# A change to a kernel

A Trainium2 kernel in raw Bass. Each change is traced through the code before it is run; then its result is given, and at the end why.

## The inputs

From the reference program:

~~~python
kernel_name = 'mk_lm_tower_d1_tok_ids256_r4_63e016'
~~~

The reference program's inputs, by name, type and shape:

~~~text
x: int32 [8, 512]
L0_tok_E0: float32 [25000, 75]
L0_tok_E1: float32 [25000, 75]
L0_tok_W0: float32 [75, 64]
L0_tok_b0: float32 [64]
L0_tok_W1: float32 [75, 64]
L0_tok_b1: float32 [64]
L0_tok_Wa: float32 [64, 1]
L0_tok_ba: float32 [1]
L0_attn_Q: float32 [8, 32, 64]
L0_attn_K: float32 [8, 32, 64]
L0_attn_VO: float32 [8, 64, 64]
L0_ffn_W1: float32 [64, 256]
L0_ffn_b1: float32 [256]
L0_ffn_Wg: float32 [256, 8]
L0_ffn_bg: float32 [8]
L0_ffn_Wd: float32 [8, 256, 64]
L0_ffn_bd: float32 [8, 64]
~~~

## The kernel

This version passes the check below. Parts that the changes do not touch are left out, as marked.

~~~python
from contextlib import ExitStack
import numpy as np
import concourse.bass as bass
from concourse import mybir
FP32 = mybir.dt.float32
FP32R = mybir.dt.float32r
INT32 = mybir.dt.int32
ALU = mybir.AluOpType
ACT = mybir.ActivationFunctionType
AX = mybir.AxisListType
B, T, C = 8, 512, 64
EMB = 75
H, R = 8, 32
HID, NE = 256, 8
P = 128
J = T // P
HG = P // R
G = H // HG
M = HID // P
NT = H * J
PAIRS = H // 2
PT = 2 * J
GR = 2 * PAIRS
QUAD = NT // GR
LEAD = 4
S_BANKS, ST_BANKS, SH_BANKS = 3, 2, 2
P_BUFS = 2 * QUAD
VOW = 2 * C + 2
EW = C + 1
EPS = 1e-5
EXP_LN = "natural_log_exp_and_others"
GELU = "gelu_and_others"
QO, KO, FO, WCOLS = 0, 256, 512, 768
FIRST, LAST = -19, GR * B + 15
BEFORE = (
    ("x_t", -8), ("vo30", 9), ("vo31", 9), ("y1", 16), ("e0_t", -14), ("e1_t", -14), ("vo00", 3), ("vo01", 3),
    ("x2_t", 12), ("vo10", 5), ("vo11", 5), ("k1", -2), ("vo20", 7), ("vo21", 7))
BEHIND = (
    ("row1", 0), ("row2", 2), ("q0", -8), ("k0", -8), ("y2", 17), ("y3", 18), ("p0", -13), ("p1", -13),
    ("row3", 4), ("row0", -2), ("q1", -4), ("hid0", 13), ("hid1", 13), ("gate", 14), ("y0", 15))
OTHERS = {
    "gather": -18, "logits": -12, "alpha": -11, "blend": -11, "moments0": -10, "power0": -10, "normal0": -9, "xa": -9,
    "moments1": 10, "power1": 10, "normal1": 11, "route": 15, "out": 20}
OTHERS.update({f"{name}{h}": h - 6 for name in ("stackq", "stackk") for h in range(H)})
OTHERS.update({f"{name}{p}": 2 * p + at for name, at in (("parts", -2), ("shift", -2), ("ctx", 2), ("acc", 3)) for p in range(PAIRS)})
OTHERS.update({f"mix{j}": 16 + j for j in range(J)})
OTHERS.update({"ev0": 15, "ev1": 16, "ev2": 17, "ev3": 18})
WHEN = {**dict(BEFORE + BEHIND), **OTHERS}
MOVED = {("stackq4", 0): -1, ("stackq5", 0): -2, ("q1", 0): -4, ("k1", 0): -5}
MOVED.update({("e0_t", 1): -5, ("e1_t", 1): -5, ("p0", 1): -6, ("p1", 1): -6})
MOVED.update({("gather", 1): -8, ("logits", 1): -5, ("alpha", 1): -5, ("blend", 1): -5, ("moments0", 1): 2, ("power0", 1): 2})
MOVED.update({(name, 1): 2 for name in ("normal0", "xa")})
MOVED.update({(name, 1): 2 for name in ("x_t", "q0", "k0")})
MOVED.update({("y0", B - 2): 2, ("y1", B - 2): 2, ("y2", B - 2): 1})
MOVED.update({(f"ev{j}", B - 2): 4 - j for j in range(J)})
MOVED.update({(f"mix{j}", B - 2): 3 for j in range(J)})
MOVED.update({(name, B - 1): -1 for name in ("moments1", "power1", "normal1", "x2_t", "hid0", "hid1", "gate", "route")})
MOVED.update({(name, B - 3): 4 for name in ("y1", "ev1", "mix1", "y2", "ev2", "mix2", "y3", "ev3", "mix3", "out")})
SPARE = {("y2", B - 3): 0, ("y3", B - 3): 1,
         ("y0", B - 2): 0, ("y1", B - 2): 1, ("y2", B - 2): 2, ("y3", B - 2): 3,
         ("y0", B - 1): 4, ("y1", B - 1): 0, ("y2", B - 1): 1, ("y3", B - 1): 2}
ON_POOL = {B - 2: (0, 1, 2), B - 1: ()}
ON_DVE = ((B - 2, 3), (B - 1, 0), (B - 1, 1), (B - 1, 2), (B - 1, 3))
POOL_SUMS = ((B - 1, 0), (B - 1, 2))
BR = 32
def due(s, name):
    return [b for b in range(B) if GR * b + WHEN[name] + MOVED.get((name, b), 0) == s]
def claims(s, table):
    return [(name, b) for name, _ in table for b in due(s, name)]
CLAIMS = [use for s in range(FIRST, LAST) for table in (BEFORE, BEHIND) for use in claims(s, table) if use not in SPARE]
PLACE = {use: n for n, use in enumerate(CLAIMS)}
LINKS = {"alpha": 3, "ln1": 4, "ln2": 4, "gate": 7}
def lm_tower(nc, tokens, emb, emb_WB, wa_row, ba_col, weights, vo, vo_last, fb1, Wg, bg_bd, WdT, out):
    ctx = ExitStack()
    with ctx:
        def sb(name, shape, dt=FP32):
            return ctx.enter_context(nc.sbuf_tensor(name, shape, dt))
        def pb(name):
            return ctx.enter_context(nc.psum_tensor(name, [P, 512], FP32))
        def sem(name):
            return ctx.enter_context(nc.semaphore(name))
        ident = sb("ident", [P, P])
        emb_w = sb("emb_w", [EMB + 1, 2, EW])
        wa = sb("wa", [EMB + 1, C])
        ba = sb("ba", [EMB + 1, 1])
        wa_prod = sb("wa_prod", [EMB + 1, 2, C])
        wa_sum = sb("wa_sum", [EMB + 1, 2])
        w_raw = sb("w_raw", [P, WCOLS])
        w_hi = sb("w_hi", [P, WCOLS], FP32R)
        w_lo = sb("w_lo", [P, WCOLS], FP32R)
        vo_raw = sb("vo_raw", [P, PAIRS, C])
        vo_base = sb("vo_base", [P, PAIRS, C])
        vox = sb("vox", [P, PAIRS, VOW])
        fb1_s = sb("fb1_s", [P, M])
        wg = sb("wg", [P, M, NE])
        bg_bd_s = sb("bg_bd_s", [P, NE + NE * C])
        wd = sb("wd", [P, M, NE * C])
        rank = sb("rank", [P, NE])
        half = sb("half", [P, J])
        idx = sb("idx", [P, B, J], INT32)
        rows = [sb(f"rows{n}", [P, J, 2 * EMB]) for n in range(2)]
        rows_t = sb("rows_t", [EMB + 1, 2, T])
        proj_s = sb("proj_s", [P, J, 2, EW])
        lw = sb("lw", [P, J * 2, C])
        logit = sb("logit", [P, J, 2])
        lmax = sb("lmax", [P, J])
        alpha = sb("alpha", [P, J, 2])
        lsum = sb("lsum", [P, J])
        h_all = sb("h_all", [P, B, J, C])
        stats = [sb(f"stats{n}", [P, J, 6]) for n in range(2)]
        mv = [sb(f"mv{n}", [P, J, 2]) for n in range(2)]
        sq = [sb(f"sq{n}", [P, J, C]) for n in range(2)]
        var = [sb(f"var{n}", [P, J]) for n in range(2)]
        rstd = [sb(f"rstd{n}", [P, J]) for n in range(2)]
        xs = [sb(f"xs{n}", [P, J, 2 * C], FP32R) for n in range(2)]
        xt = [sb(f"xt{n}", [P, T], FP32R) for n in range(2)]
        xa = [sb(f"xa{n}", [P, J, C]) for n in range(2)]
        raw_q = [sb(f"raw_q{g}", [P, 2, T], FP32R) for g in range(G)]
        raw_k = [sb(f"raw_k{g}", [P, 2, T], FP32R) for g in range(G)]
        qst = [sb(f"qst{n}", [3 * R + 2, H, T], FP32R) for n in range(2)]
        kst = [sb(f"kst{n}", [3 * R + 2, H, T], FP32R) for n in range(2)]
        neg_max = sb("neg_max", [P, NT])
        shift_s = [sb(f"shift_s{n}", [P, 2, PT], FP32R) for n in range(2)]
        shift_t = [sb(f"shift_t{n}", [2 * PT, P], FP32R) for n in range(2)]
        prob = sb("prob", [P, P_BUFS, T])
        ctx_s = [sb(f"ctx_s{n}", [P, T]) for n in range(2)]
        rden = sb("rden", [P, 2 * PAIRS, 2, 2])
        z = [sb(f"z{n}", [P, J, 2, C]) for n in range(2)]
        zsum = sb("zsum", [P, J, C])
        h1 = [sb(f"h1{n}", [P, J, C]) for n in range(3)]
        hid = [sb(f"hid{n}", [P, M, T]) for n in range(2)]
        bias = sb("bias", [2 * BR, NE * C], FP32R)
        share = sb("share", [2 * BR, P], FP32R)
        gl = sb("gl", [P, J, NE])
        gmax = sb("gmax", [P, J])
        gd = sb("gd", [P, J, NE])
        ge = sb("ge", [P, J, NE])
        gsum = sb("gsum", [P, J])
        gp = sb("gp", [P, J])
        geq = sb("geq", [P, J, NE])
        gtop = sb("gtop", [P, J])
        coef = [sb(f"coef{n}", [P, J, NE]) for n in range(2)]
        yb = sb("yb", [P, J, NE, C])
        yc = sb("yc", [P, NE, C])
        w7 = sb("w7", [P, J, NE, C])
        res = [sb(f"res{n}", [P, J, C]) for n in range(2)]
        s_ps = [pb(f"s_ps{n}") for n in range(S_BANKS)]
        st_ps = [pb(f"st_ps{n}") for n in range(ST_BANKS)]
        ctx_ps = pb("ctx_ps")
        sh_ps = [pb(f"sh_ps{n}") for n in range(SH_BANKS)]
        def bank(name, b):
            if (name, b) in SPARE:
                return (s_ps + st_ps)[SPARE[name, b]]
            return sh_ps[PLACE[name, b] % SH_BANKS]
        emb_loaded, w_loaded, vo_loaded, late_loaded = sem("emb_loaded"), sem("w_loaded"), sem("vo_loaded"), sem("late_loaded")
        w_split, vox_ready, ident_ready, const_ready = sem("w_split"), sem("vox_ready"), sem("ident_ready"), sem("const_ready")
        ones_ready, minus_ready = sem("ones_ready"), [sem(f"minus_ready{n}") for n in range(2)]
        idx_loaded, idx_rest = sem("idx_loaded"), sem("idx_rest")
        rows_loaded = [[sem(f"rows_loaded{n}{j}") for j in range(J)] for n in range(2)]
        filled = {name: sem(f"filled_{name}") for name, _ in BEFORE + BEHIND}
        emptied = {name: sem(f"emptied_{name}") for name, _ in BEFORE + BEHIND}
        high_ready = {f"{w}{g}": sem(f"high_ready_{w}{g}") for w in "qk" for g in range(G)}
        wa_ready, alpha_in, alpha_exp, alpha_ready = sem("wa_ready"), sem("alpha_in"), sem("alpha_exp"), sem("alpha_ready")
        mixed, h_ready = sem("mixed"), sem("h_ready")
        var_ready = [sem(f"var_ready{n}") for n in range(2)]
        rstd_ready = [sem(f"rstd_ready{n}") for n in range(2)]
        xs_ready = [sem(f"xs_ready{n}") for n in range(2)]
        xa_ready = sem("xa_ready")
        stacked = [sem(f"stacked{h}") for h in range(H)]
        s_done, max_done = sem("s_done"), sem("max_done")
        high_shift, shift_ready = sem("high_shift"), sem("shift_ready")
        shift_stored = [sem(f"shift_stored{p}") for p in range(PAIRS)]
        st_done, p_done, pv_done, ctx_read = sem("st_done"), sem("p_done"), sem("pv_done"), sem("ctx_read")
        rden_ready, zsum_ready, acc_done = sem("rden_ready"), sem("zsum_ready"), sem("acc_done")
        gate_in, gate_exp, coef_ready = sem("gate_in"), sem("gate_exp"), sem("coef_ready")
        res_ready, out_stored = sem("res_ready"), [sem(f"out_stored{n}") for n in range(2)]
        mix_step, tail_step, tail_mixed = sem("mix_step"), sem("tail_step"), sem("tail_mixed")
        bias_ready, pool_step, pool_mixed = sem("bias_ready"), sem("pool_step"), sem("pool_mixed")
        link_sem = {name: sem(f"link_{name}") for name in LINKS}
        STACK = 6 * 16
        block = ctx.enter_context(nc.Block())
        def at_least(eng, sema, value):
            if value > 0:
                eng.wait_ge(sema, value)
        def stack_rows(eng, b, h, dst, src, slot, part):
            r = (h % HG) * R
            eng.dma_start(dst[b % 2][slot * R:(slot + 1) * R, h, :].bitcast(FP32),
                          src[h // HG][r:r + R, part, :].bitcast(FP32)).then_inc(stacked[h], 16)
        def stack_free(eng, b, h):
            at_least(eng, st_done, NT * (b - 2) + PT * (h // 2 + 1))
            at_least(eng, s_done, NT * (b - 1) + J * (h + 1))
        def stack_queries(eng, b, h):
            stack_free(eng, b, h)
            eng.wait_ge(high_ready[f"q{h // HG}"], b + 1)
            stack_rows(eng, b, h, qst, raw_q, 0, 0)
            stack_rows(eng, b, h, qst, raw_q, 2, 0)
            eng.wait_ge(emptied[f"q{h // HG}"], b + 1)
            stack_rows(eng, b, h, qst, raw_q, 1, 1)
        def stack_keys(eng, b, h):
            stack_free(eng, b, h)
            eng.wait_ge(high_ready[f"k{h // HG}"], b + 1)
            stack_rows(eng, b, h, kst, raw_k, 0, 0)
            stack_rows(eng, b, h, kst, raw_k, 1, 0)
            eng.wait_ge(emptied[f"k{h // HG}"], b + 1)
            stack_rows(eng, b, h, kst, raw_k, 2, 1)
        def store_shift(sp, b, p):
            sp.wait_ge(emptied[f"row{p}"], b + 1)
            at_least(sp, st_done, NT * (b - 2) + PT * (p + 1))
            for part in range(2):
                sp.dma_start(qst[b % 2][3 * R + part:3 * R + part + 1, 2 * p:2 * p + 2, :].bitcast(FP32).rearrange("o h (c q) -> o (h c) q", q=P),
                             shift_t[p % 2][part * PT:(part + 1) * PT, :].bitcast(FP32)).then_inc(shift_stored[p], 16)
        def mixed_before(b, j):
            return sum(k in ON_POOL.get(r, range(J)) for r in range(b + 1) for k in range(J if r < b else j))
        def store_out(sp, b):
            if b in ON_POOL:
                sp.wait_ge(res_ready, mixed_before(b, J))
                sp.wait_ge(tail_mixed, sum(row <= b for row, j in ON_DVE if (row, j) not in POOL_SUMS))
                if b == B - 1:
                    sp.wait_ge(pool_mixed, len(POOL_SUMS))
            else:
                sp.wait_ge(res_ready, J * (b + 1))
            sp.dma_start(out[b, :, :].rearrange("(p j) c -> p (j c)", j=J), res[b % 2][:, :, :].rearrange("p j c -> p (j c)")).then_inc(out_stored[b % 2], 16)
# ... lines 223 to 255 left out
        EMB_ALL, W_ALL, VO_ALL, LATE_ALL = 16 * 3, 16 * 2, 16 * 3, 16 * 4
        GP = nc.gpsimd
        def gather(pool, b):
            pool.wait_ge(idx_loaded if b == 0 else idx_rest, 16)
            at_least(pool, filled["e1_t"], b - 1)
            if b == 2:
                pool.wait_ge(stacked[HG], STACK)
            for j in range(J):
                GP.indirect_dma_start(out=rows[b % 2][:, j, :], out_offset=None, in_=emb,
                                      in_offset=bass.IndirectOffsetOnAxis(ap=idx[:, b, j:j + 1], axis=0)
                                      ).then_inc(rows_loaded[b % 2][j], 16)
        def mix_embeddings(eng, b):
            eng.wait_ge(alpha_ready, b + 1)
            ops = GP if b > 1 else nc.vector
            aflat = alpha[:, :, :].rearrange("p j n -> p (j n)").unsqueeze(2).to_broadcast([P, 2 * J, C])
            ops.tensor_tensor(lw[:, :, :], proj_s[:, :, :, 0:C].rearrange("p j n c -> p (j n) c"), aflat, ALU.mult).then_inc(mixed, 1)
            eng.wait_ge(mixed, b + 1)
            w4 = lw[:, :, :].rearrange("p (j n) c -> p j n c", n=2)
            ops.tensor_tensor(h_all[:, b, :, :], w4[:, :, 0, :], w4[:, :, 1, :], ALU.add).then_inc(h_ready, 1)
        def inverse_std(pool, b, n):
            pool.wait_ge(var_ready[n], b + 1)
            GP.tensor_tensor(rstd[n][:, :], var[n][:, :], half[:, :], ALU.pow).then_inc(rstd_ready[n], 1)
        def copy_x(pool, b):
            pool.wait_ge(link_sem["ln1"], LINKS["ln1"] * b + 3)
            at_least(pool, pv_done, NT // 2 * (b - 1))
            GP.tensor_copy(xa[b % 2][:, :, 0:C - 1], sq[0][:, :, 0:C - 1]).then_inc(xa_ready, 1)
        def accumulate_heads(eng, b, p):
# ... lines 283 to 294 left out
            ops.tensor_tensor(h1[b % 3][:, :, :], before, zsum[:, :, :], ALU.add).then_inc(acc_done, 1)
        def mix(pool, b, j):
            if j not in ON_POOL.get(b, range(J)):
                return
            pool.wait_ge(emptied[f"y{j}"], b + 1)
# ... lines 300 to 315 left out
        def sum_experts(pool, b, j):
            k = POOL_SUMS.index((b, j))
            y = w7[:, j, :, :]
            pool.wait_ge(tail_step, sum(1 if use in POOL_SUMS else 4 for use in ON_DVE[:ON_DVE.index((b, j))]) + 1)
            GP.tensor_tensor(y[:, 0:4, :], y[:, 0:4, :], y[:, 4:8, :], ALU.add).then_inc(pool_step, 1)
            pool.wait_ge(pool_step, 3 * k + 1)
            GP.tensor_tensor(y[:, 0:2, :], y[:, 0:2, :], y[:, 2:4, :], ALU.add).then_inc(pool_step, 1)
            pool.wait_ge(pool_step, 3 * k + 2)
            GP.tensor_tensor(y[:, 0, :], y[:, 0, :], y[:, 1, :], ALU.add).then_inc(pool_step, 1)
            pool.wait_ge(pool_step, 3 * k + 3)
            GP.tensor_tensor(res[b % 2][:, j, :], y[:, 0, :], h1[b % 3][:, j, :], ALU.add).then_inc(pool_mixed, 1)
        @block.gpsimd
        def _(pool):
# ... lines 329 to 337 left out
            for s in range(FIRST, LAST):
                for b in due(s, "power1"):
                    inverse_std(pool, b, 1)
                for j in range(J):
                    for b in due(s, f"mix{j}"):
                        if b == B - 2 and j == 0:
                            pool.wait_ge(xs_ready[1], B)
                        mix(pool, b, j)
                if B - 1 in due(s, "route"):
                    for b, j in POOL_SUMS:
                        sum_experts(pool, b, j)
# ... lines 349 to 361 left out
        AC = nc.scalar
        def exp_probs(act, b, t):
            act.wait_ge(st_done, NT * b + t + 1)
            at_least(act, pv_done, NT // 2 * b + t // 2 - P_BUFS // 2 + 1)
            AC.activation(prob[:, t % P_BUFS, :], st_ps[t % ST_BANKS][:, :], ACT.Exp, scale=-1.0).then_inc(p_done, 1)
        def rows_out(act, b, n):
            act.wait_ge(filled[f"e{n}_t"], b + 1)
            at_least(act, filled[f"p{n}"], b)
            AC.activation(rows_t[0:EMB, n, :], bank(f"e{n}_t", b)[0:EMB, :], ACT.Copy).then_inc(emptied[f"e{n}_t"], 1)
        def proj_out(act, b, n):
            act.wait_ge(filled[f"p{n}"], b + 1)
            at_least(act, mixed, b)
            AC.activation(proj_s[:, :, n, :], bank(f"p{n}", b)[:, 0:J * EW].rearrange("p (j c) -> p j c", c=EW), ACT.Copy).then_inc(emptied[f"p{n}"], 1)
        def alpha_weights(act, b):
            act.wait_ge(alpha_in, b + 1)
            AC.activation(alpha[:, :, :], logit[:, :, :], ACT.Exp).then_inc(alpha_exp, 1)
        def x_out(act, b, n):
            name = ("x_t", "x2_t")[n]
            act.wait_ge(filled[name], b + 1)
            if n == 0:
                at_least(act, filled["k1"], b)
            else:
                at_least(act, filled["hid1"], b)
            AC.activation(xt[n][:, :], bank(name, b)[:, :], ACT.Copy).then_inc(emptied[name], 1)
        def split_high(act, b, g, which):
            name = f"{which}{g}"
            raw, scale = (raw_q, -1.0 / C ** 0.5) if which == "q" else (raw_k, 1.0)
            act.wait_ge(filled[name], b + 1)
            for h in range(g * HG, (g + 1) * HG):
                at_least(act, stacked[h], STACK * b)
            AC.activation(raw[g][:, 0, :], bank(name, b)[:, :], ACT.Copy, scale=scale).then_inc(high_ready[name], 1)
        def row_out(act, b, p):
            act.wait_ge(filled[f"row{p}"], b + 1)
            if p >= 2:
                act.wait_ge(shift_stored[p - 2], 32 * (b + 1))
            else:
                at_least(act, shift_stored[p + 2], 32 * b)
            AC.activation(shift_t[p % 2][:, :], bank(f"row{p}", b)[0:2 * PT, 0:P], ACT.Copy).then_inc(emptied[f"row{p}"], 1)
        def ctx_out(act, b, p):
            act.wait_ge(pv_done, NT // 2 * b + J * (p + 1))
            if p >= 2:
                act.wait_ge(filled[f"vo{p - 2}1"], b + 1)
            else:
                at_least(act, filled[f"vo{p + 2}1"], b)
            AC.activation(ctx_s[p % 2][:, :], ctx_ps[:, :], ACT.Copy).then_inc(ctx_read, 1)
        def gelu(act, b, m):
            act.wait_ge(filled[f"hid{m}"], b + 1)
            at_least(act, filled["y3"], b - 1)
            AC.activation(hid[b % 2][:, m, :], bank(f"hid{m}", b)[:, :], ACT.Gelu, bias=fb1_s[:, m:m + 1]).then_inc(emptied[f"hid{m}"], 1)
        def copy_experts(act, b, j):
            act.wait_ge(filled[f"y{j}"], b + 1)
            act.wait_ge(res_ready, mixed_before(b - 1, j + 1))
            AC.activation(yb[:, j, :, :].rearrange("p e c -> p (e c)"), bank(f"y{j}", b)[:, :], ACT.Copy).then_inc(emptied[f"y{j}"], 1)
        def gate_weights(act, b):
            act.wait_ge(gate_in, b + 1)
            AC.activation(ge[:, :, :], gd[:, :, :], ACT.Exp).then_inc(gate_exp, 1)
        @block.scalar
        def _(act):
# ... lines 420 to 422 left out
            for s in range(FIRST, LAST):
# ... lines 424 to 428 left out
                for n in range(2):
                    for b in due(s, f"e{n}_t"):
                        if b > 0 or n == 0:
                            rows_out(act, b, n)
                for b in due(s, "x2_t"):
                    if b == B - 1:
                        for j in ON_POOL[B - 2]:
                            copy_experts(act, B - 2, j)
                    x_out(act, b, 1)
                for b in due(s, "k1"):
                    if b > 0:
                        split_high(act, b, 1, "k")
# ... lines 441 to 473 left out
        def links(dve, name, b, before=0):
            count = [before]
            def link(ins):
                count[0] += 1
                ins.then_inc(link_sem[name], 1)
                assert count[0] <= LINKS[name]
            def after():
                dve.wait_ge(link_sem[name], LINKS[name] * b + count[0])
            return link, after
        V = nc.vector
        def wide(small, n):
            return small.unsqueeze(2).to_broadcast([P, J, n])
        def row_max(dve, b, n):
            dve.wait_ge(s_done, NT * b + n + 1)
            V.tensor_reduce(neg_max[:, n:n + 1], s_ps[(NT * b + n) % S_BANKS][:, :], AX.X, ALU.min).then_inc(max_done, 1)
        def logit_offsets(dve, b):
            link, after = links(dve, "alpha", b)
            dve.wait_ge(emptied["p0"], b + 1)
            dve.wait_ge(emptied["p1"], b + 1)
            logits = proj_s[:, :, :, C]
            link(V.tensor_reduce(lmax[:, :], logits, AX.X, ALU.max))
            after()
            at_least(dve, alpha_exp, b)
            V.tensor_tensor(logit[:, :, :], logits, wide(lmax[:, :], 2), ALU.subtract).then_inc(alpha_in, 1)
        def alpha_norm(dve, b):
            link, after = links(dve, "alpha", b, 1)
            dve.wait_ge(alpha_exp, b + 1)
            link(V.tensor_reduce(lsum[:, :], alpha[:, :, :], AX.X, ALU.add))
            after()
            link(V.reciprocal(lsum[:, :], lsum[:, :]))
            after()
            V.tensor_tensor(alpha[:, :, :], alpha[:, :, :], wide(lsum[:, :], 2), ALU.mult).then_inc(alpha_ready, 1)
        def source(b, n):
            return h_all[:, b, :, :] if n == 0 else h1[b % 3][:, :, :]
# ... lines 508 to 522 left out
        def normalise(dve, b, n):
            link, after = links(dve, f"ln{n + 1}", b, 2)
            dve.wait_ge(rstd_ready[n], b + 1)
            if n == 0:
                at_least(dve, xa_ready, b)
            for j in range(J):
                last = V.tensor_scalar(sq[n][:, j, :], source(b, n)[:, j, :], mv[n][:, j, 0:1], rstd[n][:, j:j + 1], ALU.subtract, ALU.mult)
            link(last)
            after()
            at_least(dve, filled[("x_t", "x2_t")[n]], b)
            link(V.tensor_copy(xs[n][:, :, 0:C], sq[n][:, :, :]))
        def low_part(dve, b, n):
            links(dve, f"ln{n + 1}", b, 4)[1]()
            V.tensor_tensor(xs[n][:, :, C:2 * C], sq[n][:, :, :], xs[n][:, :, 0:C].bitcast(FP32), ALU.subtract).then_inc(xs_ready[n], 1)
        def split_low(dve, b, g, which):
            name = f"{which}{g}"
            raw, scale = (raw_q, -1.0 / C ** 0.5) if which == "q" else (raw_k, 1.0)
            if b == 0 and g == 1:
                dve.wait_ge(filled[name], 1)
                V.tensor_scalar(raw[g][:, 0, :], bank(name, b)[:, :], scale, None, ALU.mult).then_inc(high_ready[name], 1)
            dve.wait_ge(high_ready[name], b + 1)
            V.scalar_tensor_tensor(raw[g][:, 1, :], bank(name, b)[:, :], scale, raw[g][:, 0, :].bitcast(FP32), ALU.mult, ALU.subtract).then_inc(emptied[name], 1)
        def shift_parts(dve, b, p):
            dve.wait_ge(max_done, NT * b + PT * (p + 1))
            if p >= 2:
                dve.wait_ge(filled[f"row{p - 2}"], b + 1)
            else:
                at_least(dve, filled[f"row{p + 2}"], b)
            nm = neg_max[:, PT * p:PT * (p + 1)]
            V.tensor_copy(shift_s[p % 2][:, 0, :], nm).then_inc(high_shift, 1)
            dve.wait_ge(high_shift, PAIRS * b + p + 1)
            V.tensor_tensor(shift_s[p % 2][:, 1, :], nm, shift_s[p % 2][:, 0, :].bitcast(FP32), ALU.subtract).then_inc(shift_ready, 1)
        def normalise_heads(dve, b, p, u):
            name = f"vo{p}{u}"
            dve.wait_ge(filled[name], b + 1)
            ps = bank(name, b)[:, 0:2 * VOW].rearrange("p (c w) -> p c w", w=VOW)
            own = rden[:, 2 * p + u, :, :]
            V.reciprocal(own, ps[:, :, 2 * C:2 * C + 2]).then_inc(rden_ready, 1)
            dve.wait_ge(rden_ready, 2 * (PAIRS * b + p) + u + 1)
            at_least(dve, acc_done, PAIRS * b + p - 1)
            V.tensor_tensor(z[p % 2][:, 2 * u:2 * u + 2, :, :], ps[:, :, 0:2 * C].rearrange("p c (h e) -> p c h e", e=C),
                            own.unsqueeze(3).to_broadcast([P, 2, 2, C]), ALU.mult).then_inc(emptied[name], 1)
        def gate_logits(dve, b):
            link, after = links(dve, "gate", b)
            dve.wait_ge(filled["gate"], b + 1)
            ps = bank("gate", b)[:, 0:J * NE].rearrange("p (j e) -> p j e", e=NE)
            V.tensor_tensor(gl[:, :, :], ps, bg_bd_s[:, 0:NE].unsqueeze(1).to_broadcast([P, J, NE]), ALU.add).then_inc(emptied["gate"], 1)
            dve.wait_ge(emptied["gate"], b + 1)
            link(V.tensor_reduce(gmax[:, :], gl[:, :, :], AX.X, ALU.max))
            after()
            V.tensor_tensor(gd[:, :, :], gl[:, :, :], wide(gmax[:, :], NE), ALU.subtract).then_inc(gate_in, 1)
        def rank_tops(dve, b):
            link, after = links(dve, "gate", b, 1)
            dve.wait_ge(gate_in, b + 1)
            link(V.tensor_scalar(geq[:, :, :], gd[:, :, :], 0.0, None, ALU.is_ge))
            after()
            link(V.tensor_tensor(geq[:, :, :], geq[:, :, :], rank[:, :].unsqueeze(1).to_broadcast([P, J, NE]), ALU.mult))
            after()
            link(V.tensor_reduce(gtop[:, :], geq[:, :, :], AX.X, ALU.max))
            after()
            link(V.tensor_tensor(geq[:, :, :], geq[:, :, :], wide(gtop[:, :], NE), ALU.is_equal))
        def route(dve, b):
            link, after = links(dve, "gate", b, 5)
            dve.wait_ge(gate_exp, b + 1)
            link(V.tensor_reduce(gsum[:, :], ge[:, :, :], AX.X, ALU.add))
            after()
            link(V.reciprocal(gp[:, :], gsum[:, :]))
            after()
            at_least(dve, res_ready, J * (b - 1))
            V.tensor_tensor(coef[b % 2][:, :, :], geq[:, :, :], wide(gp[:, :], NE), ALU.mult).then_inc(coef_ready, 1)
        def y_out(dve, b, j):
            dve.wait_ge(filled[f"y{j}"], b + 1)
            at_least(dve, res_ready, J * (b - 1) + j + 1)
            V.tensor_tensor(yb[:, j, :, :].rearrange("p e c -> p (e c)"), bank(f"y{j}", b)[:, :], bg_bd_s[:, NE:], ALU.add).then_inc(emptied[f"y{j}"], 1)
        def bias_rows(dve):
            V.memset(share[:, :].bitcast(FP32), 1.0 / BR).then_inc(bias_ready, 1)
            V.tensor_copy(bias[:, :], bg_bd_s[0:2 * BR, NE:]).then_inc(bias_ready, 1)
            dve.wait_ge(bias_ready, 2)
            low = bias[BR:2 * BR, :]
            V.tensor_tensor(low, bg_bd_s[BR:2 * BR, NE:], low.bitcast(FP32), ALU.subtract).then_inc(bias_ready, 1)
        def scale_experts(dve, b, j):
            steps = sum(1 if use in POOL_SUMS else 4 for use in ON_DVE[:ON_DVE.index((b, j))])
            y = w7[:, j, :, :]
            dve.wait_ge(filled[f"y{j}"], b + 1)
            dve.wait_ge(coef_ready, b + 1)
            dve.wait_ge(out_stored[b % 2], 16 * (b // 2))
            V.tensor_tensor(y, bank(f"y{j}", b)[:, :].rearrange("p (e c) -> p e c", c=C),
                            coef[b % 2][:, j, :].unsqueeze(2).to_broadcast([P, NE, C]), ALU.mult).then_inc(tail_step, 1)
            if (b, j) in POOL_SUMS:
                return
            dve.wait_ge(tail_step, steps + 1)
            V.tensor_tensor(y[:, 0:4, :], y[:, 0:4, :], y[:, 4:8, :], ALU.add).then_inc(tail_step, 1)
            dve.wait_ge(tail_step, steps + 2)
            V.tensor_tensor(y[:, 0:2, :], y[:, 0:2, :], y[:, 2:4, :], ALU.add).then_inc(tail_step, 1)
            dve.wait_ge(tail_step, steps + 3)
            V.tensor_tensor(y[:, 0, :], y[:, 0, :], y[:, 1, :], ALU.add).then_inc(tail_step, 1)
            dve.wait_ge(tail_step, steps + 4)
            V.tensor_tensor(res[b % 2][:, j, :], y[:, 0, :], h1[b % 3][:, j, :], ALU.add).then_inc(tail_mixed, 1)
        def head_values(dve):
            dve.wait_ge(vox_ready, 1)
            dve.wait_ge(vo_loaded, VO_ALL)
            dve.wait_ge(ident_ready, 2)
            for d in range(2):
                rows_ = slice(d * C, (d + 1) * C)
                V.tensor_tensor(vox[rows_, :, d * C:(d + 1) * C], vo_raw[rows_, :, :], vo_base[rows_, :, :], ALU.subtract).then_inc(vox_ready, 1)
                V.tensor_copy(vox[:, :, 2 * C + d:2 * C + d + 1], ident[:, (d + 1) * C - 1:(d + 1) * C].unsqueeze(1).to_broadcast([P, PAIRS, 1])).then_inc(vox_ready, 1)
        @block.vector
        def _(dve):
            for n in range(2):
                V.memset(xa[n][:, :, C - 1:C], 1.0).then_inc(ones_ready, 1)
            V.memset(vox[:, :, :], 0.0).then_inc(vox_ready, 1)
            V.memset(kst[0][3 * R:3 * R + 2, :, :].bitcast(FP32), -1.0).then_inc(minus_ready[0], 1)
            dve.wait_ge(emb_loaded, EMB_ALL)
            V.tensor_tensor(wa_prod[:, :, :], emb_w[:, :, 0:C], wa[:, :].unsqueeze(1).to_broadcast([EMB + 1, 2, C]), ALU.mult).then_inc(wa_ready, 1)
            dve.wait_ge(wa_ready, 1)
            V.tensor_reduce(wa_sum[:, :], wa_prod[:, :, :], AX.X, ALU.add).then_inc(wa_ready, 1)
            dve.wait_ge(wa_ready, 2)
            V.tensor_scalar(emb_w[:, :, C], wa_sum[:, :], ba[:, 0:1], None, ALU.add).then_inc(wa_ready, 1)
            dve.wait_ge(w_loaded, W_ALL)
            V.tensor_copy(w_hi[:, :], w_raw[:, :]).then_inc(w_split, 1)
            dve.wait_ge(w_split, 1)
            V.tensor_tensor(w_lo[:, :], w_raw[:, :], w_hi[:, :].bitcast(FP32), ALU.subtract).then_inc(w_split, 1)
            V.memset(kst[1][3 * R:3 * R + 2, :, :].bitcast(FP32), -1.0).then_inc(minus_ready[1], 1)
            for s in range(FIRST, LAST):
                for q in range(2):
                    b, n = divmod(QUAD * (s + LEAD) - 1 + q, NT)
                    if 0 <= b < B:
                        row_max(dve, b, n)
                    if q == 0:
                        for p in range(PAIRS):
                            for b in due(s, f"parts{p}"):
                                shift_parts(dve, b, p)
                for b in due(s, "ev1"):
                    if b < B - 2:
                        y_out(dve, b, 1)
                for p in range(PAIRS):
                    for u in range(2):
                        for b in due(s, f"vo{p}{u}"):
                            normalise_heads(dve, b, p, u)
                for b in due(s, "k1"):
                    split_low(dve, b, 1, "k")
                if 1 in due(s, "normal0"):
                    normalise(dve, 1, 0)
                for q in range(2, QUAD):
                    b, n = divmod(QUAD * (s + LEAD) - 1 + q, NT)
                    if 0 <= b < B:
                        row_max(dve, b, n)
                for b in due(s, "acc3"):
                    if b == B - 1:
                        accumulate_heads(dve, b, PAIRS - 1)
                for b in due(s, "e1_t"):
                    if b == 0:
                        dve.wait_ge(const_ready, 3)
                        dve.wait_ge(filled["e1_t"], 1)
                        V.tensor_copy(rows_t[0:EMB, 1, :], bank("e1_t", 0)[0:EMB, :]).then_inc(emptied["e1_t"], 1)
                        head_values(dve)
                for b in due(s, "route"):
                    rank_tops(dve, b)
                    route(dve, b)
                    if b == B - 2:
                        bias_rows(dve)
                    if b == B - 1:
                        for j in range(J):
                            scale_experts(dve, b, j)
                for b in due(s, "normal0"):
                    if b != 1:
                        normalise(dve, b, 0)
                    low_part(dve, b, 0)
                for b in due(s, "logits"):
                    logit_offsets(dve, b)
                for b in due(s, "normal1"):
                    normalise(dve, b, 1)
                    low_part(dve, b, 1)
                for b in due(s, "moments1"):
                    moments(dve, b, 1)
                for b in due(s, "alpha"):
                    alpha_norm(dve, b)
                    if b < 2:
                        mix_embeddings(dve, b)
                for b in due(s, "moments0"):
                    moments(dve, b, 0)
                for which in "qk":
                    for b in due(s, f"{which}0"):
                        split_low(dve, b, 0, which)
                for b in due(s, "q1"):
                    split_low(dve, b, 1, "q")
                for b in due(s, "gate"):
                    if b == 0:
                        dve.wait_ge(late_loaded, LATE_ALL)
                        dve.wait_ge(const_ready, 2)
                    if b == B - 1:
                        scale_experts(dve, B - 2, J - 1)
                    gate_logits(dve, b)
                for j in (0, 2, 3):
                    for b in due(s, f"ev{j}"):
                        if b < B - 2:
                            y_out(dve, b, j)
        PE = nc.tensor
        claimed = []
        def claim(pe, name, b):
            if (name, b) in SPARE:
                pe.wait_ge(max_done, NT * B)
                if b == B - 3:
                    return
                pe.wait_ge(p_done, NT * B)
                if b == B - 2 and name in ("y0", "y1"):
                    pe.wait_ge(emptied["y2" if name == "y0" else "y3"], b)
                if b == B - 1 and name != "y0":
                    pe.wait_ge(emptied[f"y{int(name[1]) - 1}"], b)
                return
            n = PLACE[name, b]
            assert len(claimed) == n
            claimed.append((name, b))
            if n >= SH_BANKS:
                prev, prev_b = CLAIMS[n - SH_BANKS]
                pe.wait_ge(emptied[prev], prev_b + 1)
        def scores(pe, b, n):
            h, c = divmod(n, J)
            k = NT * b + n
            if c == 0:
                pe.wait_ge(stacked[h], STACK * (b + 1))
            at_least(pe, max_done, k - S_BANKS + 1)
            PE.matmul(s_ps[k % S_BANKS][:, :], qst[b % 2][0:3 * R, h, c * P:(c + 1) * P], kst[b % 2][0:3 * R, h, :],
                      start=True, stop=True).then_inc(s_done, 1)
        def scores_t(pe, b, t):
            p, c, d = t // PT, (t % PT) // 2, t % 2
            h = 2 * p + d
            if t % PT == 0:
                pe.wait_ge(shift_stored[p], 32 * (b + 1))
            at_least(pe, p_done, NT * b + t - ST_BANKS + 1)
            PE.matmul(st_ps[t % ST_BANKS][:, :], kst[b % 2][:, h, c * P:(c + 1) * P], qst[b % 2][:, h, :],
                      start=True, stop=True).then_inc(st_done, 1)
        def context(pe, b, m):
            p, c = divmod(m, J)
            if m == 0:
                pe.wait_ge(xa_ready, b + 1)
            if c == 0:
                at_least(pe, ctx_read, PAIRS * b + p)
            pe.wait_ge(p_done, NT * b + 2 * m + 2)
            for d in range(2):
                last = PE.matmul(ctx_ps[d * C:(d + 1) * C, :], xa[b % 2][:, c, :], prob[:, (2 * m + d) % P_BUFS, :],
                                 start=(c == 0), stop=(c == J - 1))
            last.then_inc(pv_done, 1)
        def transposes(pe, name, b, pieces, rows_):
            claim(pe, name, b)
            for j, piece in enumerate(pieces):
                last = PE.transpose(bank(name, b)[0:rows_, j * P:(j + 1) * P], piece, ident[:, :])
            last.then_inc(filled[name], 1)
        def keep_warm(times):
            for _ in range(times):
                PE.matmul(ctx_ps[:, 0:P], ident[:, :], ident[:, :], start=True, stop=True)
        def embed_t(pe, b, n):
            name = f"e{n}_t"
            claim(pe, name, b)
            for j in range(J):
                if n == 0:
                    pe.wait_ge(rows_loaded[b % 2][j], 16 * (b // 2 + 1))
                last = PE.transpose(bank(name, b)[0:EMB, j * P:(j + 1) * P], rows[b % 2][:, j, n * EMB:(n + 1) * EMB], ident[:, :])
                if b == 0 and n == 0 and j < J - 1:
                    keep_warm(3)
            last.then_inc(filled[name], 1)
        def embed_proj(pe, b, n):
            name = f"p{n}"
            claim(pe, name, b)
            pe.wait_ge(emptied[f"e{n}_t"], b + 1)
            for j in range(J):
                last = PE.matmul(bank(name, b)[:, j * EW:(j + 1) * EW], rows_t[:, n, j * P:(j + 1) * P], emb_w[:, n, :], start=True, stop=True)
            last.then_inc(filled[name], 1)
        def two_pass(out_ap, o, moving):
            PE.matmul(out_ap, w_hi[:, o:o + P], moving, start=True, stop=False)
            return PE.matmul(out_ap, w_lo[:, o:o + P], moving, start=False, stop=True)
        def project_qk(pe, b, g, which):
            name = f"{which}{g}"
            claim(pe, name, b)
            pe.wait_ge(emptied["x_t"], b + 1)
            two_pass(bank(name, b)[:, :], (QO if which == "q" else KO) + g * P, xt[0][:, :]).then_inc(filled[name], 1)
        def shift_row(pe, b, p):
            pe.wait_ge(shift_ready, PAIRS * b + p + 1)
            transposes(pe, f"row{p}", b, [shift_s[p % 2][:, :, :].bitcast(FP32).rearrange("p a t -> p (a t)")], 2 * PT)
        def project_out(pe, b, p, u):
            name = f"vo{p}{u}"
            claim(pe, name, b)
            pe.wait_ge(ctx_read, PAIRS * b + p + 1)
            for c in range(2):
                q = (2 * u + c) * P
                last = PE.matmul(bank(name, b)[:, c * VOW:(c + 1) * VOW], ctx_s[p % 2][:, q:q + P], vox[:, p, :], start=True, stop=True)
            last.then_inc(filled[name], 1)
        def hidden(pe, b, m):
            name = f"hid{m}"
            claim(pe, name, b)
            pe.wait_ge(emptied["x2_t"], b + 1)
            two_pass(bank(name, b)[:, :], FO + m * P, xt[1][:, :]).then_inc(filled[name], 1)
        def gate(pe, b):
            claim(pe, "gate", b)
            for m in range(M):
                pe.wait_ge(emptied[f"hid{m}"], b + 1)
            for j in range(J):
                for m in range(M):
                    last = PE.matmul(bank("gate", b)[:, j * NE:(j + 1) * NE], hid[b % 2][:, m, j * P:(j + 1) * P], wg[:, m, :],
                                     start=(m == 0), stop=(m == M - 1))
            last.then_inc(filled["gate"], 1)
        def expert_part(pe, b, j, m):
            name = f"y{j}"
            if m == 0:
                claim(pe, name, b)
                if b >= B - 2:
                    pe.wait_ge(bias_ready, 3)
                    PE.matmul(bank(name, b)[:, :], share[:, :], bias[:, :], start=True, stop=False)
            last = PE.matmul(bank(name, b)[:, :], hid[b % 2][:, m, j * P:(j + 1) * P], wd[:, m, :], start=(m == 0 and b < B - 2), stop=(m == M - 1))
            if m == M - 1:
                last.then_inc(filled[name], 1)
        def experts(pe, b, j):
            for m in range(M):
                expert_part(pe, b, j, m)
        def next_layer_in(pe, b, n):
            pe.wait_ge(xs_ready[n], b + 1)
            transposes(pe, ("x_t", "x2_t")[n], b, [xs[n][:, j, :].bitcast(FP32) for j in range(J)], P)
        @block.tensor
        def _(pe):
            pe.wait_ge(ident_ready, 2)
            keep_warm(12)
            for s in range(FIRST, LAST):
                if s == 0:
                    pe.wait_ge(ones_ready, 2)
                    pe.wait_ge(minus_ready[0], 1)
                if s == GR:
                    pe.wait_ge(minus_ready[1], 1)
                for q in range(2):
                    b, n = divmod(QUAD * (s + LEAD) - 1 + q, NT)
                    if 0 <= b < B:
                        scores(pe, b, n)
                    if q == 0 and 0 <= s < GR * B:
                        for t in range(2):
                            scores_t(pe, s // GR, s % GR * QUAD + t)
                for b in due(s, "x_t"):
                    next_layer_in(pe, b, 0)
                for u in range(2):
                    for b in due(s, f"vo3{u}"):
                        if b == B - 1 and u == 0:
                            expert_part(pe, B - 2, 0, 0)
                        project_out(pe, b, 3, u)
                for b in due(s, "y1"):
                    experts(pe, b, 1)
                for n in range(2):
                    for b in due(s, f"e{n}_t"):
                        embed_t(pe, b, n)
                for u in range(2):
                    for b in due(s, f"vo0{u}"):
                        if b == 0 and u == 0:
                            pe.wait_ge(vox_ready, 5)
                        project_out(pe, b, 0, u)
                for b in due(s, "x2_t"):
                    next_layer_in(pe, b, 1)
                    if b == B - 1:
                        expert_part(pe, B - 2, 3, 0)
                for u in range(2):
                    for b in due(s, f"vo1{u}"):
                        project_out(pe, b, 1, u)
                for b in due(s, "k1"):
                    project_qk(pe, b, 1, "k")
                    if b == 0:
                        keep_warm(8)
                for u in range(2):
                    for b in due(s, f"vo2{u}"):
                        project_out(pe, b, 2, u)
                for q in range(2, QUAD):
                    b, n = divmod(QUAD * (s + LEAD) - 1 + q, NT)
                    if 0 <= b < B:
                        scores(pe, b, n)
                if 0 <= s < GR * B:
                    for t in range(2, QUAD):
                        scores_t(pe, s // GR, s % GR * QUAD + t)
                if 1 <= s <= GR * B:
                    for m in range(2):
                        context(pe, (s - 1) // GR, (s - 1) % GR * 2 + m)
                for b in due(s, "row1"):
                    shift_row(pe, b, 1)
                for b in due(s, "row2"):
                    shift_row(pe, b, 2)
                for which in "qk":
                    for b in due(s, f"{which}0"):
                        if b == 0:
                            pe.wait_ge(w_split, 2)
                        project_qk(pe, b, 0, which)
                for b in due(s, "y2"):
                    if b != B - 3:
                        experts(pe, b, 2)
                for b in due(s, "y3"):
                    if b not in (B - 3, B - 2):
                        experts(pe, b, 3)
                for n in range(2):
                    for b in due(s, f"p{n}"):
                        if b == 0 and n == 0:
                            pe.wait_ge(const_ready, 3)
                            pe.wait_ge(wa_ready, 3)
                        embed_proj(pe, b, n)
                        if b == 1 and n == 1:
                            keep_warm(4)
                for p in (3, 0):
                    for b in due(s, f"row{p}"):
                        shift_row(pe, b, p)
                for b in due(s, "q1"):
                    project_qk(pe, b, 1, "q")
                for m in range(M):
                    for b in due(s, f"hid{m}"):
                        hidden(pe, b, m)
                        if b == B - 2 and m == M - 1:
                            experts(pe, B - 3, 2)
                            experts(pe, B - 3, 3)
                        if b == B - 1 and m == M - 1:
                            expert_part(pe, B - 2, 3, 1)
                for b in due(s, "gate"):
                    if b == 0:
                        pe.wait_ge(late_loaded, LATE_ALL)
                    gate(pe, b)
                for b in due(s, "y0"):
                    if b == B - 2:
                        expert_part(pe, b, 0, 1)
                    else:
                        experts(pe, b, 0)
def kernel(x, L0_tok_E0, L0_tok_E1, L0_tok_W0, L0_tok_b0, L0_tok_W1, L0_tok_b1, L0_tok_Wa, L0_tok_ba,
           L0_attn_Q, L0_attn_K, L0_attn_VO, L0_ffn_W1, L0_ffn_b1, L0_ffn_Wg, L0_ffn_bg, L0_ffn_Wd, L0_ffn_bd):
    import concourse.bacc as bacc
    from concourse.bass_utils import run_bass_kernel_spmd
    a = np.ascontiguousarray
    weights = [np.asarray(L0_attn_Q).reshape(H * R, C).T, np.asarray(L0_attn_K).reshape(H * R, C).T, np.asarray(L0_ffn_W1)]
    VO = np.asarray(L0_attn_VO).reshape(PAIRS, 2, C, C)
    arrays = {
        "tokens": a(x),
        "emb": a(np.concatenate([np.asarray(L0_tok_E0), np.asarray(L0_tok_E1)], axis=1)),
        "emb_WB": a(np.stack([np.concatenate([np.asarray(w), np.asarray(b).reshape(1, C)]) for w, b in ((L0_tok_W0, L0_tok_b0), (L0_tok_W1, L0_tok_b1))], axis=1)),
        "wa_row": a(np.asarray(L0_tok_Wa).reshape(1, C)),
        "ba_col": a(np.concatenate([np.zeros((EMB, 1), np.float32), np.asarray(L0_tok_ba).reshape(1, 1)])),
        "weights": a(np.concatenate(weights, axis=1)),
        "vo": a(VO.transpose(1, 2, 0, 3).reshape(2 * C, PAIRS, C)),
        "vo_last": a(VO[:, :, C - 1, :].transpose(1, 0, 2).reshape(2, PAIRS * C)),
        "fb1": a(np.asarray(L0_ffn_b1).reshape(M, P).T),
        "Wg": a(L0_ffn_Wg),
        "bg_bd": a(np.concatenate([np.asarray(L0_ffn_bg).reshape(1, NE), np.asarray(L0_ffn_bd).reshape(1, NE * C)], axis=1)),
        "WdT": a(np.asarray(L0_ffn_Wd).transpose(1, 0, 2).reshape(HID, NE * C)),
    }
    nc = bacc.Bacc("TRN2", target_bir_lowering=False, num_devices=1)
    aps = {n: nc.dram_tensor(n, v.shape, mybir.dt.from_np(v.dtype), kind="ExternalInput").ap() for n, v in arrays.items()}
    out = nc.dram_tensor("out", (B, T, C), FP32, kind="ExternalOutput").ap()
    lm_tower(nc, out=out, **aps)
    r = run_bass_kernel_spmd(nc, [arrays], core_ids=[0])
    return r.results[0]["out"]
~~~

## The check

Each version is built for the chip and then run in the instruction-level simulator with its race detector on. The run must end, and the outputs must be finite and agree with the reference within bounds. A version can fail by a data race, a semaphore race, a deadlock, NaN or inf, wrong values, a read of memory that it has not written, or a refusal by the build. The simulator fills memory that was never written with NaN and refuses most reads of bytes that still belong to an earlier tile.

## Change 1, to the kernel above

~~~diff
--- before.py
+++ after.py
@@ -34,17 +34,17 @@
 FIRST, LAST = -19, GR * B + 15
 BEFORE = (
     ("x_t", -8), ("vo30", 9), ("vo31", 9), ("y1", 16), ("e0_t", -14), ("e1_t", -14), ("vo00", 3), ("vo01", 3),
-    ("x2_t", 12), ("vo10", 5), ("vo11", 5), ("k1", -2), ("vo20", 7), ("vo21", 7))
+    ("x2_t", 12), ("vo10", 5), ("vo11", 5), ("k1", -2), ("y3", 22), ("vo20", 7), ("vo21", 7))
 BEHIND = (
-    ("row1", 0), ("row2", 2), ("q0", -8), ("k0", -8), ("y2", 17), ("y3", 18), ("p0", -13), ("p1", -13),
+    ("row1", 0), ("row2", 2), ("q0", -8), ("k0", -8), ("y2", 17), ("p0", -13), ("p1", -13),
     ("row3", 4), ("row0", -2), ("q1", -4), ("hid0", 13), ("hid1", 13), ("gate", 14), ("y0", 15))
 OTHERS = {
     "gather": -18, "logits": -12, "alpha": -11, "blend": -11, "moments0": -10, "power0": -10, "normal0": -9, "xa": -9,
-    "moments1": 10, "power1": 10, "normal1": 11, "route": 15, "out": 20}
+    "moments1": 10, "power1": 10, "normal1": 11, "route": 15, "out": 24}
 OTHERS.update({f"{name}{h}": h - 6 for name in ("stackq", "stackk") for h in range(H)})
 OTHERS.update({f"{name}{p}": 2 * p + at for name, at in (("parts", -2), ("shift", -2), ("ctx", 2), ("acc", 3)) for p in range(PAIRS)})
-OTHERS.update({f"mix{j}": 16 + j for j in range(J)})
-OTHERS.update({"ev0": 15, "ev1": 16, "ev2": 17, "ev3": 18})
+OTHERS.update({f"mix{j}": 16 + j + j // 3 * 4 for j in range(J)})
+OTHERS.update({"ev0": 15, "ev1": 16, "ev2": 17, "ev3": 22})
 WHEN = {**dict(BEFORE + BEHIND), **OTHERS}
 MOVED = {("stackq4", 0): -1, ("stackq5", 0): -2, ("q1", 0): -4, ("k1", 0): -5}
 MOVED.update({("e0_t", 1): -5, ("e1_t", 1): -5, ("p0", 1): -6, ("p1", 1): -6})
@@ -55,7 +55,8 @@
 MOVED.update({(f"ev{j}", B - 2): 4 - j for j in range(J)})
 MOVED.update({(f"mix{j}", B - 2): 3 for j in range(J)})
 MOVED.update({(name, B - 1): -1 for name in ("moments1", "power1", "normal1", "x2_t", "hid0", "hid1", "gate", "route")})
-MOVED.update({(name, B - 3): 4 for name in ("y1", "ev1", "mix1", "y2", "ev2", "mix2", "y3", "ev3", "mix3", "out")})
+MOVED.update({(name, B - 3): 4 for name in ("y1", "ev1", "mix1", "y2", "ev2", "mix2")})
+MOVED.update({("out", B - 2): -4, ("out", B - 1): -4, ("y3", B - 1): -4})
 SPARE = {("y2", B - 3): 0, ("y3", B - 3): 1,
          ("y0", B - 2): 0, ("y1", B - 2): 1, ("y2", B - 2): 2, ("y3", B - 2): 3,
          ("y0", B - 1): 4, ("y1", B - 1): 0, ("y2", B - 1): 1, ("y3", B - 1): 2}
@@ -661,6 +662,9 @@
                             normalise_heads(dve, b, p, u)
                 for b in due(s, "k1"):
                     split_low(dve, b, 1, "k")
+                for b in due(s, "ev3"):
+                    if b < B - 2:
+                        y_out(dve, b, 3)
                 if 1 in due(s, "normal0"):
                     normalise(dve, 1, 0)
                 for q in range(2, QUAD):
@@ -713,7 +717,7 @@
                     if b == B - 1:
                         scale_experts(dve, B - 2, J - 1)
                     gate_logits(dve, b)
-                for j in (0, 2, 3):
+                for j in (0, 2):
                     for b in due(s, f"ev{j}"):
                         if b < B - 2:
                             y_out(dve, b, j)
@@ -882,6 +886,9 @@
                     project_qk(pe, b, 1, "k")
                     if b == 0:
                         keep_warm(8)
+                for b in due(s, "y3"):
+                    if b not in (B - 3, B - 2):
+                        experts(pe, b, 3)
                 for u in range(2):
                     for b in due(s, f"vo2{u}"):
                         project_out(pe, b, 2, u)
@@ -907,9 +914,6 @@
                 for b in due(s, "y2"):
                     if b != B - 3:
                         experts(pe, b, 2)
-                for b in due(s, "y3"):
-                    if b not in (B - 3, B - 2):
-                        experts(pe, b, 3)
                 for n in range(2):
                     for b in due(s, f"p{n}"):
                         if b == 0 and n == 0:
~~~

### Trace

1. Hunks in order.
 - The tables: `y3` moves from BEHIND at offset 18 to BEFORE at 22, between `k1` and `vo20`. `out` goes 20→24, `mix3` 19→23, `ev3` 18→22. This changes CLAIMS and PLACE, so it changes which `sh_ps` bank each use gets and which `emptied` it waits for.
 - MOVED: B-3 loses its shift of 4 for y3, ev3, mix3 and out. `out` of B-2 and B-1, and `y3` of B-1, get -4.
 - DVE: `y_out(…,3)` moves to just after `split_low` of k1 and leaves the late loop (`yb[:,3]`, `emptied["y3"]`).
 - PE: `experts(pe,b,3)` moves to just after k1 (`hid[b % 2]`, `filled["y3"]`).

2. Steps with GR = 8. Rows 0..4: y3 and ev3 at 22, 30, 38, 46, 54; mix3 at 23..55; out at 24..56. Row 5: y3 and ev3 at 62, mix3 at 63, out at 64, the same as before. Row 6: out 48+24-4 = 68, as before; y3 at 70 is skipped by `b not in (B - 3, B - 2)`. Row 7: y3 56+22-4 = 74 and out 76, both as before. mix3 of row 6 lands at 74 and that of row 7 at 79, past the last step 78; both calls would return anyway, since `ON_POOL` gives (0,1,2) and (). ev3 of rows 6 and 7 is barred on DVE by `b < B - 2`. No work is lost in the printed loops.

3. Does `assert len(claimed) == n` still hold? Residue 6 at s = 22: BEFORE gives k1(3), y3(0); BEHIND gives row0(3), gate(1). PE order is k1 loop, y3 loop, scores, row0, gate. That matches. At s = 54: k1(7), y3(4), row0(7), gate(5), again in order. Row 5 is in SPARE and not in CLAIMS, and its PE call stays behind `hidden(B-2, 1)` at s = 61. Row 7 is SPARE too, so its claim returns early. At residue 2 the old y3 has gone from table and code alike. The assertion holds.

4. New bank neighbours, two banks. Around s = 22: hid0(1), hid1(1), k1(3), y3(0), row0(3), gate(1), vo20(2), vo21(2). y3 waits for `emptied["hid1"]`, row0 for k1, gate for `emptied["y3"]`, vo20 for row0, vo21 for gate. Around s = 18: y2(0), e0(4), e1(4), row2(2), vo00(2), vo01(2), p0, p1; vo00 now waits for e1 and vo01 for row2. At s = 50, with no e's left: vo31, y2, row2, vo00, vo01, so vo00 waits for y2, emptied at ev2 in step 49. Every reuse has a wait with the previous row's count, so two engines cannot meet in one bank through these claims.

5. Can these waits close a circle? PE at s = 22 needs hid1(1) emptied before scores q = 2. That gelu needs `filled["hid1"]` from s = 21 and `filled["y3"]` ≥ 0. The ACT place of the gelu is left out; the old k1 already waited for hid0 at this very point, and the old row0 for hid1 in this step. Nothing printed makes the gelu depend on later PE work.
 DVE at s = 22: row_max q0,q1, parts0, split_low k1, then y_out 3, then row_max q2,q3. PE issues q0,q1, k1 and y3 before q2. So DVE waits only for PE work whose own waits do not need DVE's later entries. row0 needs split_low k1, and gate needs y_out 3; both precede `gate_logits` on DVE. No circle.

6. Is `hid[b % 2]` overwritten before the later y3 reads it? Gelu waits `at_least(act, filled["y3"], b - 1)`. Row 2 at s = 29 needs count 1, given by y3(0) at 22. Row 6 at 61 needs 5, and y3(4) is at 54. Row 7 at 68 needs 6, with y3(5) at 61. y3 remains the last reader of each row: y0, y1, y2 of row 4 are at 47, 48, 49. The Trainium skill's TensorE page says MATMULs start and complete in program order, so the increment on the last one covers the earlier readers. The wait also cannot starve, the steps being earlier.

7. Is the mix order, on which `res_ready` counts depend, kept? Row 0: 16, 17, 18, 23; row 1 mix0: 24. Row 4: 48, 49, 50, 55; row 5: 56, 61, 62, 63; row 6: 67. Order is by row and then j, so counts 1, 2, 3, 4, 5… mean the same mixes. `y_out(b,3)` waits `J * (b - 1) + j + 1` = 4b: at s = 30, b = 1, it needs 4, given by mix3(0) at 23. Row 5 needs 20, complete at 55. So `yb[:, 3]` is not overwritten under its reader. On the other side `mix` waits `emptied[f"y{j}"]` ≥ b+1 before reading it.

8. `coef[b % 2]` now lives to mix3 at 8b+23. `route` of b+2 at 8b+31 waits `res_ready` ≥ J(b+1), which includes that mix. `route` of b+1 also falls in step 8b+23, but writes the other buffer and needs only 4b. For row 7 at s = 70 the count is 24, reached by mix3(5) at 63. Closed.

9. `h1[b % 3]` is read at 8b+23. The next writer is acc0 of b+3 at 8b+27. accumulate_heads and mix are partly left out, so their exact waits are not read here. A wait for every mix of b-3 would still be met by earlier steps, and the Pool order of the two does not change.

10. `res[b % 2]`: store_out waits `res_ready` ≥ J(b+1) at 8b+24, one step after mix3, the old margin. The next writer is mix0(b+2) at 8b+32, later than the store is issued; its wait is among the left-out lines. Could SP, held at step 24, starve the stacks? PE's scores at step s use head about s+4, while stack h is issued at h-6, two steps ahead, and mix3 hangs only on DVE step 22. No cycle appears. Rows 6 and 7: `scale_experts` waits `out_stored[b % 2]` ≥ 48; outs 0, 2, 4 are at 24, 40, 56 and outs 1, 3, 5 at 32, 48, 64, before steps 69 and 70.

11. Spare-bank tail: y1(6) at 66 waits `emptied["y3"]` ≥ 6. ev3(5) at 62 gives it, and it is still the sixth increment. y3(5)'s claim needs `max_done` 256, whose last row_max is q = 0 at s = 60, ahead of PE's s = 61. The `filled["y3"]` order is rows 0..4, then 61, 68, 74. `copy_experts` for row 6 at 67 asks 21..23 of `res_ready`, present since 63. The tail keeps its old timing.

12. Weighing: the change moves y3, its evacuation, mix and store as one group and preserves each counting order. The riskiest access is the PE's late read of `hid[b % 2]` against the gelu two rows on, closed by `at_least(act, filled["y3"], b - 1)`. Next is the changed bank succession, closed by `pe.wait_ge(emptied[prev], prev_b + 1)`. What remains is the unseen ACT, Pool and SP placement. The forecast is a pass.

Verdict before the run: it passes the check (chance of passing: 91 in 100).

### Result

The version passed the check.

## Why change 1 passed

A near version deadlocked:

~~~text
DeadlockException: Deadlock detected!
simulate(): machine quiescent with 13 timeline(s) still parked — deadlock:
  Core 0: DVE waits for PE, PE waits for DVE.
  Core 0: DVE is stuck at I-3822 (TensorTensor, kernel.py:570): filled_gate (Sem148) is 1 and must be >= 2. PE I-5994 (Matmult, kernel.py:822) would add 1, but comes 8 instructions after I-5986, where PE is stuck; 6 more instructions would add to it.
  Core 0: PE is stuck at I-5986 (EventSemaphore, just before kernel.py:822): emptied_y3 (Sem162) is 0 and must be >= 1. DVE I-3828 (TensorTensor, kernel.py:597) would add 1, but comes 3 instructions after I-3822, where DVE is stuck; 5 more instructions would add to it.
[cut]
~~~

From that version to this one:

~~~diff
--- before.py
+++ after.py
@@ -663,4 +663,7 @@
                 for b in due(s, "k1"):
                     split_low(dve, b, 1, "k")
+                for b in due(s, "ev3"):
+                    if b < B - 2:
+                        y_out(dve, b, 3)
                 if 1 in due(s, "normal0"):
                     normalise(dve, 1, 0)
@@ -715,5 +718,5 @@
                         scale_experts(dve, B - 2, J - 1)
                     gate_logits(dve, b)
-                for j in (0, 2, 3):
+                for j in (0, 2):
                     for b in due(s, f"ev{j}"):
                         if b < B - 2:
~~~

The tight spot is step 22. There `CLAIMS` reads k1(3), y3(0), row0(3), gate(1), and `SH_BANKS` is 2, so gate(1) takes the bank y3(0) has just used. `claim` makes PE wait on `pe.wait_ge(emptied[prev], prev_b + 1)`, that is `emptied["y3"]` ≥ 1.

The one increment that can meet this is `y_out(dve, 0, 3)` on DVE. In the passing version it is issued after `split_low` of k1, before `gate_logits(dve, 1)`, whose wait needs `filled["gate"]` ≥ 2. PE issues y3(0) before gate(1), so neither wait needs later work of the other engine.

The near version left j = 3 in the late loop, behind `gate_logits`. Its message shows this cycle: DVE I-3822 holds at filled_gate 1 of 2, PE I-5986 holds at emptied_y3 0 of 1, and I-3828, which would free the bank, comes 3 instructions after I-3822. The two hunks move exactly that call.

The deciding rule comes from the code: a bank's evacuation must stand on its queue ahead of any wait for the bank's next user. The longer lives of `hid`, `yb` and `coef` are closed by `at_least(act, filled["y3"], b - 1)` and the `res_ready` counts in `y_out` and `route`.

On a chip. No chip run of this version is shown, and a pass in the simulator leaves that open.

The trace in hindsight. The forecast was right. Step 5 decided it, with the bank order of step 4: row0 and gate need `split_low` of k1 and `y_out` 3, and "both precede `gate_logits` on DVE". The near version's message shows the second of these the wrong way round: `y_out` 3 behind `gate_logits`.

Step 11 is false in one number: "asks 21..23 of `res_ready`, present since 63". Row 5 mixes at 56, 61, 62 and 63, so count 23 is there at step 62; step 63 brings 24. The finding is untouched. Step 5 also misorders DVE's start of step 22: `shift_parts` runs under `if q == 0`, between the row maxima of q0 and q1 and not after both. It still precedes `split_low` and `y_out` 3, so the argument stands.

Steps 5, 9 and 10 leaned on left-out lines: the gelu's place on ACT, the waits of accumulate_heads and mix, and the store's place on SP. The passing run shows no deadlock and no reported race there in the simulator.

To carry over. When a use of a rotating PSUM bank is moved to another step, find the next use that gets its bank, and check that the evacuation stands on its engine's queue before that engine's wait for this next use.
